# A change to a kernel

A Trainium2 kernel in Tile for eight cores. Each change is traced through the code before it is run; then its result is given, and at the end why.

## The inputs

From the reference program:

~~~python
kernel_name = 'mk_prb_d1_jaxref_r4_2d08ed'
~~~

The reference program's inputs, by name, type and shape, before any split over the cores:

~~~text
L0_attn_x: bfloat16 [4, 1024, 256]
L0_attn_conv_w: bfloat16 [256, 1, 4]
L0_attn_conv_b: bfloat16 [256]
L0_attn_Wd: bfloat16 [256, 256]
L0_attn_bd: bfloat16 [256]
L0_attn_Wb: bfloat16 [16, 256]
L0_attn_Wc: bfloat16 [16, 256]
L0_attn_log_a: bfloat16 [256, 16]
L0_attn_Wg: bfloat16 [256, 256]
L0_attn_bg: bfloat16 [256]
L0_attn_Wo: bfloat16 [256, 256]
L0_attn_bo: bfloat16 [256]
L0_ffn_kernel: bfloat16 [256, 256]
L0_ffn_bias: bfloat16 [256]
L0_ffn_a: bfloat16 [256, 16]
L0_ffn_b: bfloat16 [16, 256]
~~~

## The kernel

This version passes the check below.

~~~python
import numpy as np
import ml_dtypes
from concourse import bass, mybir
from concourse.libnrt import (
    PhysicalAddress,
    get_dma_mask_from_physical,
    logical_to_physical_core_id,
)
F32 = mybir.dt.float32
BF16 = mybir.dt.bfloat16
ACT = mybir.ActivationFunctionType
ALU = mybir.AluOpType
AX = mybir.AxisListType
P = 128
D = 256
N = 16
T = 1024
CH = 256
NCH = T // CH
G = 16
GB = 4
TPC = CH // P
GT = G // GB
W = CH + 2
MAGIC = 12582912.0
def input_shard_spec():
    half = ("hbm",)
    return {
        "L0_attn_x": (("core_a", "core_b"), None, None),
        "L0_attn_Wd": ("hbm", None),
        "L0_attn_bd": ("hbm",),
        "L0_attn_log_a": ("hbm", None),
        "L0_attn_Wg": ("hbm", None),
        "L0_attn_bg": ("hbm",),
    }
def _mask(src_phys, dst_phys, count, taken):
    free = get_dma_mask_from_physical(src_phys, dst_phys) & ~taken
    mine = [e for e in range(16) if free >> e & 1][:count]
    assert len(mine) == count
    return sum(1 << e for e in mine)
def _arm_info(arm):
    slot = arm.node_id_4
    lg = arm.logical
    chip = lg - lg % 8
    phys = [logical_to_physical_core_id(chip + r, slot, trn_type="TRN2") for r in range(8)]
    return lg % 8, phys
def _send(nc, cc, arm, targets, sem, src_of, dst_of, count=None):
    me, phys = _arm_info(arm)
    taken = 0
    transfers = []
    per = count or 16 // len(targets(me))
    order = sorted(targets(me), key=lambda r: get_dma_mask_from_physical(phys[me], phys[r]).bit_count())
    for r in order:
        m = _mask(phys[me], phys[r], per, taken)
        taken |= m
        pa = PhysicalAddress.from_phys(phys[r], node_id=arm.node_id_4)
        transfers.append(
            bass.RemoteDMATransfer(
                dma_engine_mask=m,
                srcs=[src_of(me, r)],
                dsts=[bass.Dst(dst_of(me, r), rid=pa.rid, pnc=pa.pnc, write_sem=sem.sem)],
                alu_op=bass.HOSTGEN_ALU_COPY,
            )
        )
    cc.remote_dma_fused(transfers)
def kernel(tc, ins, outs):
    import contextlib
    nc = tc.nc
    x = ins["L0_attn_x"]
    out = outs[0]
    pool_eng = mybir.EngineType.Pool
    E = mybir.EngineType
    eye_np = np.eye(P, dtype=ml_dtypes.bfloat16)
    ef_np = np.zeros((P, G * P + 248), dtype=ml_dtypes.bfloat16)
    for j in range(G * P):
        ef_np[j // N, j] = 1
    for k in range(P):
        ef_np[k, G * P + 120 + k // N] = 1
    eye_d = nc.inline_tensor(eye_np, name="eye_c")
    ef_d = nc.inline_tensor(ef_np, name="ef_c")
    with contextlib.ExitStack() as st:
        const = st.enter_context(tc.tile_pool(name="const", bufs=1))
        ps = st.enter_context(tc.tile_pool(name="ps", bufs=4, space=bass.MemoryType.PSUM))
        ps_y = st.enter_context(tc.tile_pool(name="psy", bufs=2, space=bass.MemoryType.PSUM))
        ps_o = st.enter_context(tc.tile_pool(name="pso", bufs=2, space=bass.MemoryType.PSUM))
        def ctile(shape, dtype, name):
            return const.tile(shape, dtype, name=name)
        zbuf = ctile([P, NCH, 2, P], BF16, "zbuf")
        gbuf = ctile([P, NCH, 8, D], BF16, "gbuf")
        nc.gpsimd.memset(gbuf[:].rearrange("p a b c -> p (a b c)").bitcast(F32), 0.0)
        cc = st.enter_context(
            tc.collective(replica_groups=[list(range(8))], shared_outs=[zbuf[:], gbuf[:]], sems=2 * NCH)
        )
        st.enter_context(tc.manual_schedule(engines={E.Activation, E.DVE, E.Pool, E.PE, E.SP}))
        nc.scalar.preload_act_table_set("natural_log_exp_and_others")
        xs = ctile([P, T // P, D], BF16, "xs")
        xv = x[0].rearrange("(j p) d -> p j d", p=P)
        nc.sync.dma_start(out=xs[:, 0:2, :], in_=xv[:, 0:2, :])
        ident = ctile([P, P], BF16, "ident")
        nc.scalar.dma_start(out=ident[:], in_=eye_d[:, :])
        cw = ctile([P, 2, 4], BF16, "cw")
        nc.scalar.dma_start(out=cw[:], in_=ins["L0_attn_conv_w"].rearrange("(h p) o k -> p h (o k)", p=P))
        nc.sync.dma_start(out=xs[:, 2:5, :], in_=xv[:, 2:5, :])
        nc.sync.dma_start(out=xs[:, 5:8, :], in_=xv[:, 5:8, :])
        cbt = ctile([P, 2], BF16, "cbt")
        nc.scalar.dma_start(out=cbt[:], in_=ins["L0_attn_conv_b"].rearrange("(h p) -> p h", p=P))
        wd = ctile([P, D], BF16, "wd")
        nc.sync.dma_start(out=wd[:], in_=ins["L0_attn_Wd"][:, :])
        wbc = ctile([2 * N, D], BF16, "wbc")
        nc.scalar.dma_start(out=wbc[0:N, :], in_=ins["L0_attn_Wb"][:, :])
        nc.sync.dma_start(out=wbc[N : 2 * N, :], in_=ins["L0_attn_Wc"][:, :])
        kern = ctile([P, 2, D], BF16, "kern")
        nc.gpsimd.dma_start(out=kern[:], in_=ins["L0_ffn_kernel"].rearrange("(h p) f -> p h f", p=P))
        bdg = ctile([P, 2], BF16, "bdg")
        nc.gpsimd.dma_start(out=bdg[:, 0:1], in_=ins["L0_attn_bd"].rearrange("(p o) -> p o", o=1))
        nc.gpsimd.dma_start(out=bdg[:, 1:2], in_=ins["L0_attn_bg"].rearrange("(p o) -> p o", o=1))
        la = ctile([G, P], BF16, "la")
        nc.sync.dma_start(out=la[:], in_=ins["L0_attn_log_a"].rearrange("(g e) n -> g (e n)", g=G))
        ef = ctile([P, G * P + 248], BF16, "ef")
        nc.sync.dma_start(out=ef[:], in_=ef_d[:, :])
        wg = ctile([P, D], BF16, "wg")
        nc.sync.dma_start(out=wg[:], in_=ins["L0_attn_Wg"][:, :])
        wo = ctile([P, 2, D], BF16, "wo")
        nc.sync.dma_start(out=wo[:], in_=ins["L0_attn_Wo"].rearrange("(h p) f -> p h f", p=P))
        fa = ctile([P, 2, N], BF16, "fa")
        nc.sync.dma_start(out=fa[:], in_=ins["L0_ffn_a"].rearrange("(h p) r -> p h r", p=P))
        fb = ctile([N, D], BF16, "fb")
        nc.sync.dma_start(out=fb[:], in_=ins["L0_ffn_b"][:, :])
        brow = ctile([2, 2, D], BF16, "brow")
        nc.sync.dma_start(
            out=brow[0:1], in_=ins["L0_ffn_bias"].rearrange("(o d) -> o d", o=1).unsqueeze(1).to_broadcast([1, 2, D])
        )
        nc.sync.dma_start(
            out=brow[1:2], in_=ins["L0_attn_bo"].rearrange("(o d) -> o d", o=1).unsqueeze(1).to_broadcast([1, 2, D])
        )
        par_s = nc.sync.partition_id() % 2
        par_v = nc.vector.partition_id() % 2
        par_p = nc.gpsimd.partition_id() % 2
        xres = ctile([P, NCH, D], BF16, "xres")
        xr4 = x[0].rearrange("(c q p) d -> q p c d", c=NCH, q=2)
        nc.sync.dma_start(out=xres[:], in_=xr4[bass.ds(par_s, 1)].squeeze(0))
        epst = ctile([P, 1], F32, "epst")
        nc.vector.memset(epst[:], 1e-5)
        xnT = ctile([P, 2, T + 4], BF16, "xnT")
        nc.vector.memset(xnT[:, :, 0:4], 0.0)
        ones2 = ctile([2, P], BF16, "ones2")
        nc.vector.memset(ones2[:], 1.0)
        ones1 = ctile([1, P], BF16, "ones1")
        nc.vector.memset(ones1[:], 1.0)
        NB = 8
        das, bts, hts, hcs = [], [], [], []
        for k in range(NB):
            da = ctile([P, GB, W], BF16, f"da{k}")
            nc.gpsimd.memset(da[:, :, 0:2], 0.0)
            das.append(da)
            bt = ctile([P, GB, W], BF16, f"bt{k}")
            nc.gpsimd.memset(bt[:, :, 0:2], 0.0)
            bts.append(bt)
        for k in range(4):
            hts.append(ctile([P, GB, W], BF16, f"ht{k}"))
            hcs.append(ctile([P, GB, CH], BF16, f"hc{k}"))
        urs = [ctile([P, GB, CH], BF16, f"ur{k}") for k in range(NCH * GT)]
        stats = ctile([P, T // P, 6], F32, "stats")
        mv = ctile([P, T // P, 2], F32, "mv")
        rstd = ctile([P, T // P], F32, "rstd")
        xn = ctile([P, T // P, D], BF16, "xn")
        def ln_stats(j):
            nc.vector.bn_stats(stats[:, j, :], xs[:, j, :])
            nc.vector.bn_aggr(mv[:, j, :], stats[:, j, :])
        def ln_rstd(j0, j1):
            nc.scalar.activation(rstd[:, j0:j1], mv[:, j0:j1, 1], ACT.Ln, bias=epst[:, 0:1])
            nc.scalar.activation(rstd[:, j0:j1], rstd[:, j0:j1], ACT.Exp, scale=-0.5)
        def ln_apply(j):
            nc.vector.tensor_scalar(
                xn[:, j, :], xs[:, j, :], mv[:, j, 0:1], rstd[:, j : j + 1], ALU.subtract, ALU.mult
            )
        def ptile():
            return ps.tile([P, 1024], BF16, name="pt", tag="ps")
        def pf32(name):
            return ps.tile([P, 512], F32, name=name, tag="ps")
        def xn_transpose(j0, j1, h, pt, o):
            for k, j in enumerate(range(j0, j1)):
                nc.tensor.transpose(pt[:, o + k * P : o + (k + 1) * P], xn[:, j, h * P : (h + 1) * P], ident[:])
        for j in (0, 1):
            ln_stats(j)
        ln_rstd(0, 2)
        cwd = ctile([P, 2, 4, P], BF16, "cwd")
        cwf = ctile([P, 2, 4], F32, "cwf")
        nc.gpsimd.tensor_copy(cwf[:], cw[:])
        for h in range(2):
            for k in range(4):
                nc.gpsimd.tensor_scalar(cwd[:, h, k, :], ident[:], cwf[:, h, k : k + 1], None, ALU.mult)
        cb = ctile([P, 2], F32, "cb")
        nc.gpsimd.tensor_copy(cb[:], cbt[:])
        bd = ctile([P, 2], F32, "bd")
        nc.gpsimd.tensor_copy(bd[:], bdg[:])
        nc.gpsimd.tensor_scalar(bd[:, 1:2], bd[:, 1:2], 0.5, None, ALU.mult)
        ln_stats(2)
        for j in (0, 1):
            ln_apply(j)
        pt = ptile()
        for h in range(2):
            xn_transpose(0, 2, h, pt, h * CH)
        nc.scalar.copy(xnT[:, 1, 4 : 4 + CH], pt[:, CH : 2 * CH])
        nc.vector.tensor_copy(xnT[:, 0, 4 : 4 + CH], pt[:, 0:CH])
        xc = ctile([P, 2, T], BF16, "xc")
        def conv(h, c0, c1, pc):
            for k in range(4):
                nc.tensor.matmul(
                    pc, cwd[:, h, k, :], xnT[:, h, 1 + k + c0 : 1 + k + c1], start=(k == 0), stop=(k == 3)
                )
        for j in range(3, 8):
            ln_stats(j)
        ln_rstd(2, 8)
        for h in range(2):
            pc = pf32("pc")
            conv(h, 0, CH, pc[:, 0:CH])
            nc.scalar.activation(xc[:, h, 0:CH], pc[:, 0:CH], ACT.Silu, bias=cb[:, h : h + 1])
        wT = ctile([P, 2, 2, P], BF16, "wT")
        wbcT = ctile([P, 2, 2, 8, N], BF16, "wbcT")
        pt = ptile()
        for h in range(2):
            nc.tensor.transpose(pt[:, h * P : (h + 1) * P], wd[:, h * P : (h + 1) * P], ident[:])
        for h in range(2):
            nc.tensor.transpose(pt[:, 256 + h * 32 : 288 + h * 32], wbc[:, h * P : (h + 1) * P], ident[0:32, 0:32])
        nc.vector.tensor_copy(wT[:, 0].rearrange("p b c -> p (b c)"), pt[:, 0 : 2 * P])
        for i in range(2):
            for h in range(2):
                nc.vector.tensor_copy(
                    wbcT[:, i, h],
                    pt[:, 256 + h * 32 + i * N : 256 + h * 32 + (i + 1) * N].unsqueeze(1).to_broadcast([P, 8, N]),
                )
        dt = ctile([P, T], BF16, "dt")
        u = ctile([P, T], BF16, "u")
        brep = ctile([P, T], BF16, "brep")
        crep = ctile([P, T], BF16, "crep")
        def delta(c0, c1):
            pd = pf32("pd")
            for h in range(2):
                nc.tensor.matmul(pd[:, 0 : c1 - c0], wT[:, 0, h, :], xc[:, h, c0:c1], start=(h == 0), stop=(h == 1))
            nc.scalar.activation(dt[:, c0:c1], pd[:, 0 : c1 - c0], ACT.Softplus, bias=bd[:, 0:1])
        def umul(c0, c1):
            nc.vector.tensor_tensor(
                u[:, c0:c1], dt[:, c0:c1], xc[:, bass.ds(par_v, 1), c0:c1].squeeze(1), ALU.mult
            )
        def proj(i, c0, c1, copy):
            pb = pf32("pb")
            for h in range(2):
                nc.tensor.matmul(
                    pb[:, 0 : c1 - c0], wbcT[:, i, h].rearrange("p a b -> p (a b)"), xc[:, h, c0:c1],
                    start=(h == 0), stop=(h == 1),
                )
            copy((brep, crep)[i][:, c0:c1], pb[:, 0 : c1 - c0])
        def spread(i):
            c, gb = divmod(i, GT)
            for k in range(GB):
                g = gb * GB + k
                nc.sync.dma_start(
                    out=urs[i][:, k, :],
                    in_=u[8 * g : 8 * g + 8, c * CH : (c + 1) * CH].unsqueeze(1).to_broadcast([8, N, CH]),
                )
        delta(0, CH)
        proj(0, 0, CH, nc.vector.tensor_copy)
        umul(0, CH)
        for i in range(GT):
            spread(i)
        proj(1, 0, CH, nc.vector.tensor_copy)
        for j in range(2, 8):
            ln_apply(j)
        for h in range(2):
            pt = ptile()
            xn_transpose(2, 8, h, pt, 0)
            nc.vector.tensor_copy(xnT[:, h, 4 + CH : 4 + T], pt[:, 0 : T - CH])
        pt = ptile()
        nc.tensor.transpose(pt[:, 0:G], la[:], ident[0:G, 0:G])
        acol = ctile([P, G], F32, "acol")
        nc.scalar.activation(acol[:], pt[:, 0:G], ACT.Exp)
        nc.vector.tensor_scalar(acol[:], acol[:], -1.0, None, ALU.mult)
        def decay(i):
            c, gb = divmod(i, GT)
            da = das[i % NB]
            for k2 in range(GB // 2):
                pdr = pf32("pdr")
                for k in range(2):
                    g = gb * GB + 2 * k2 + k
                    nc.tensor.matmul(
                        pdr[:, k * CH : (k + 1) * CH], ef[:, g * P : (g + 1) * P], dt[:, c * CH : (c + 1) * CH],
                        start=True, stop=True,
                    )
                for k in range(2):
                    g = gb * GB + 2 * k2 + k
                    nc.scalar.activation(
                        da[:, 2 * k2 + k, 2:W], pdr[:, k * CH : (k + 1) * CH], ACT.Exp, scale=acol[:, g : g + 1]
                    )
        def bmul(i, eng):
            sl = slice(i // GT * CH, (i // GT + 1) * CH)
            eng.tensor_tensor(
                bts[i % NB][:, :, 2:W], urs[i][:], brep[:, sl].unsqueeze(1).to_broadcast([P, GB, CH]), ALU.mult
            )
        def scan(i):
            ht = hts[i % 4]
            nc.vector.tensor_tensor_scan(
                ht[:].rearrange("p g t -> p (g t)"), das[i % NB][:].rearrange("p g t -> p (g t)"),
                bts[i % NB][:].rearrange("p g t -> p (g t)"), 0.0, ALU.mult, ALU.add,
            )
            if i + GT < NCH * GT:
                nc.vector.tensor_copy(bts[(i + GT) % NB][:, :, 1], ht[:, :, W - 1])
        def cmul(i, eng):
            sl = slice(i // GT * CH, (i // GT + 1) * CH)
            eng.tensor_tensor(
                hcs[i % 4][:], hts[i % 4][:, :, 2:W], crep[:, sl].unsqueeze(1).to_broadcast([P, GB, CH]), ALU.mult
            )
        pys = {}
        def reduce(i):
            c, gb = divmod(i, GT)
            if gb == 0:
                pys[c] = ps_y.tile([P, CH], F32, name="py", tag="py")
            for k in range(GB):
                g = gb * GB + k
                nc.tensor.matmul(
                    pys[c][:], ef[:, G * P + 120 - 8 * g : G * P + 248 - 8 * g], hcs[i % 4][:, k, :],
                    start=(g == 0), stop=(g == G - 1),
                )
        for i in range(2):
            decay(i)
        pcs = []
        for h in range(2):
            pc = ps_o.tile([P, 512], F32, name="pcb", tag="po")
            conv(h, CH, 3 * CH, pc[:])
            pcs.append(pc)
        for i in range(2, GT):
            decay(i)
        bmul(0, nc.vector)
        scan(0)
        cmul(0, nc.gpsimd)
        bmul(1, nc.vector)
        scan(1)
        cmul(1, nc.gpsimd)
        for h in range(2):
            nc.scalar.activation(xc[:, h, CH : 3 * CH], pcs[h][:], ACT.Silu, bias=cb[:, h : h + 1])
        pc = pf32("pc")
        for h in range(2):
            conv(h, 3 * CH, T, pc[:, h * CH : (h + 1) * CH])
            nc.scalar.activation(xc[:, h, 3 * CH : T], pc[:, h * CH : (h + 1) * CH], ACT.Silu, bias=cb[:, h : h + 1])
        delta(CH, 3 * CH)
        delta(3 * CH, T)
        reduce(0)
        bmul(2, nc.vector)
        scan(2)
        cmul(2, nc.gpsimd)
        bmul(3, nc.vector)
        umul(CH, 3 * CH)
        umul(3 * CH, T)
        for i in range(GT, NCH * GT):
            spread(i)
        proj(0, CH, 3 * CH, nc.scalar.copy)
        decay(GT)
        proj(1, CH, 3 * CH, nc.scalar.copy)
        decay(GT + 1)
        reduce(1)
        scan(3)
        cmul(3, nc.gpsimd)
        proj(0, 3 * CH, T, nc.scalar.copy)
        proj(1, 3 * CH, T, nc.scalar.copy)
        reduce(2)
        gate = ctile([P, T], F32, "gate")
        pt = ptile()
        for h in range(2):
            nc.tensor.transpose(pt[:, h * P : (h + 1) * P], wg[:, h * P : (h + 1) * P], ident[:])
        nc.scalar.copy(wT[:, 1].rearrange("p b c -> p (b c)"), pt[:, 0 : 2 * P])
        for c in range(2):
            pg = pf32("pg")
            for h in range(2):
                nc.tensor.matmul(
                    pg[:], wT[:, 1, h, :], xnT[:, h, 4 + c * 512 : 4 + (c + 1) * 512], start=(h == 0), stop=(h == 1)
                )
            nc.scalar.activation(gate[:, c * 512 : (c + 1) * 512], pg[:], ACT.Tanh, bias=bd[:, 1:2], scale=0.5)
        amax = ctile([P, 1], BF16, "amax")
        nc.vector.tensor_reduce(amax[:], kern[:].rearrange("p a b -> p (a b)"), AX.X, ALU.max, apply_absolute_value=True)
        pt = ptile()
        nc.tensor.transpose(pt[0:1, 0:P], amax[:], ident[:])
        am1 = ctile([1, 1], BF16, "am1")
        nc.vector.tensor_reduce(am1[:], pt[0:1, 0:P], AX.X, ALU.max)
        pm = pf32("pm")
        nc.tensor.matmul(pm[:, 0:1], ones1[:], am1[:], start=True, stop=True)
        sc = ctile([P, 1], F32, "sc")
        nc.vector.tensor_scalar(sc[:], pm[:, 0:1], float(np.float32(1.0) / np.float32(7.0)), None, ALU.mult)
        isc = ctile([P, 1], F32, "isc")
        nc.vector.reciprocal(isc[:], sc[:])
        qf = ctile([P, 2, D], F32, "qf")
        nc.vector.tensor_scalar(qf[:], kern[:], isc[:, 0:1], None, ALU.mult)
        nc.vector.tensor_scalar(qf[:], qf[:], MAGIC, None, ALU.add)
        nc.vector.tensor_scalar(qf[:], qf[:], -MAGIC, -8.0, ALU.add, ALU.max)
        nc.vector.tensor_scalar(qf[:], qf[:], 7.0, sc[:, 0:1], ALU.min, ALU.mult)
        faT = ctile([N, 2, P], BF16, "faT")
        pt = ptile()
        for h in range(2):
            nc.tensor.transpose(pt[0:N, h * P : (h + 1) * P], fa[:, h, :], ident[:])
        nc.scalar.copy(faT[:].rearrange("p a b -> p (a b)"), pt[0:N, 0 : 2 * P])
        weff = ctile([P, 2, D], BF16, "weff")
        pl = pf32("pl")
        for h in range(2):
            nc.tensor.matmul(pl[:, h * D : (h + 1) * D], faT[:, h, :], fb[:], start=True, stop=True)
        nc.vector.tensor_tensor(weff[:].rearrange("p a b -> p (a b)"), pl[:], qf[:].rearrange("p a b -> p (a b)"), ALU.add)
        woT = ctile([P, 2, D], BF16, "woT")
        pt = ptile()
        for h in range(2):
            for e in range(2):
                nc.tensor.transpose(pt[:, h * D + e * P : h * D + (e + 1) * P], wo[:, e, h * P : (h + 1) * P], ident[:])
        nc.scalar.activation(woT[:].rearrange("p a b -> p (a b)"), pt[:, 0 : 2 * D], ACT.Copy, scale=0.5)
        xo = ctile([P, 2, NCH, P], BF16, "xo")
        xw = xnT[:, :, 4 : 4 + T].rearrange("p h (c q t) -> p h c q t", c=NCH, q=2)
        nc.gpsimd.tensor_copy(xo[:].unsqueeze(3), xw[:, :, :, bass.ds(par_p, 1), :])
        po = []
        for k in range(NCH // 2):
            o = ps_o.tile([P, 2, D], F32, name="po", tag="po")
            nc.tensor.matmul(
                o[:].rearrange("p a b -> p (a b)"), ones2[:], brow[:].rearrange("p a b -> p (a b)"),
                start=True, stop=False, skip_group_check=True,
            )
            for j in range(2):
                po.append(o[:, j, :])
                for h in range(2):
                    nc.tensor.matmul(
                        o[:, j, :], xo[:, h, 2 * k + j, :], weff[:, h, :], start=False, stop=False, skip_group_check=True
                    )
        z = ctile([P, T], BF16, "z")
        osb = ctile([P, NCH, D], BF16, "osb")
        ov = out.rearrange("b (c q p) d -> c q p b d", c=NCH, q=2)
        def zmul(c):
            sl = slice(c * CH, (c + 1) * CH)
            nc.vector.scalar_tensor_tensor(z[:, sl], gate[:, sl], 1.0, pys[c][:], ALU.add, ALU.mult)
        def zsend(c):
            for arm in tc.SwitchCoreId([pool_eng], n=512):
                _send(
                    nc, cc, arm,
                    lambda me: [me - me % 2, me - me % 2 + 1],
                    cc.sems[2 * c],
                    lambda me, r: z[:, c * CH + (r % 2) * P : c * CH + (r % 2 + 1) * P],
                    lambda me, r: zbuf[:, c, me % 2, :],
                )
            cc.wait_inc(cc.sems[2 * c], 16, acquire=[zbuf[:, c]])
        def omul(c):
            for h in range(2):
                nc.tensor.matmul(
                    po[c], zbuf[:, c, h, :], woT[:, h, :], start=False, stop=True, skip_group_check=True
                )
            nc.vector.tensor_tensor(osb[:, c], po[c], xres[:, c], ALU.add)
        def osend(c):
            for arm in tc.SwitchCoreId([pool_eng], n=512):
                _send(
                    nc, cc, arm,
                    lambda me: [me - me % 8],
                    cc.sems[2 * c + 1],
                    lambda me, r: osb[:, c],
                    lambda me, r: gbuf[:, c, me, :],
                    count=2,
                )
                if arm.logical % 8 == 0:
                    cc.wait_inc(cc.sems[2 * c + 1], 16, acquire=[gbuf[:, c]])
        def store(c):
            gv = gbuf[:, c].rearrange("p (b q) d -> p b q d", q=2)
            for q in range(2):
                (nc.sync, nc.scalar)[q if c == NCH - 1 else 0].dma_start(out=ov[c, q], in_=gv[:, :, q, :])
        NI = NCH * GT
        for i in range(GT, NI):
            if i + 2 < NI:
                decay(i + 2)
            bmul(i, nc.vector)
            scan(i)
            cmul(i, nc.vector if i == NI - 1 else nc.gpsimd)
            reduce(i - 1)
            c, r = divmod(i, GT)
            if c > 0 and r == 1:
                zmul(c - 1)
                zsend(c - 1)
            if c > 0 and r == 2:
                omul(c - 1)
                osend(c - 1)
            if c > 1 and r == 0:
                store(c - 2)
        reduce(NI - 1)
        zmul(NCH - 1)
        zsend(NCH - 1)
        store(NCH - 2)
        omul(NCH - 1)
        osend(NCH - 1)
        store(NCH - 1)
~~~

## The check

Each version is built for the chip and then run in the instruction-level simulator with its race detector on. The run must end, and the outputs must be finite and agree with the reference within bounds. A version can fail by a data race, a semaphore race, a deadlock, NaN or inf, wrong values, a read of memory that it has not written, or a refusal by the build. The simulator fills memory that was never written with NaN and refuses most reads of bytes that still belong to an earlier tile. Tile gives a tile its slot at its first write; tiles of one tag take their slots in the order in which the code first writes them, while other ready work may be reordered; a deadlock over slots is found when the kernel is built.

## Change 1, to the kernel above

~~~diff
--- before.py
+++ after.py
@@ -70,14 +70,12 @@
     out = outs[0]
     pool_eng = mybir.EngineType.Pool
     E = mybir.EngineType
-    eye_np = np.eye(P, dtype=ml_dtypes.bfloat16)
-    ef_np = np.zeros((P, G * P + 248), dtype=ml_dtypes.bfloat16)
-    for j in range(G * P):
-        ef_np[j // N, j] = 1
+    k_np = np.zeros((P, P + 248), dtype=ml_dtypes.bfloat16)
     for k in range(P):
-        ef_np[k, G * P + 120 + k // N] = 1
-    eye_d = nc.inline_tensor(eye_np, name="eye_c")
-    ef_d = nc.inline_tensor(ef_np, name="ef_c")
+        k_np[k, k] = 1
+        k_np[k, P + 120 + k // N] = 1
+    k_d = nc.inline_tensor(k_np, name="k_c")
+    ud = nc.dram_tensor("u_bounce", [NCH, 8, G, CH], BF16)
     with contextlib.ExitStack() as st:
         const = st.enter_context(tc.tile_pool(name="const", bufs=1))
         ps = st.enter_context(tc.tile_pool(name="ps", bufs=4, space=bass.MemoryType.PSUM))
@@ -87,58 +85,49 @@
             return const.tile(shape, dtype, name=name)
         zbuf = ctile([P, NCH, 2, P], BF16, "zbuf")
         gbuf = ctile([P, NCH, 8, D], BF16, "gbuf")
-        nc.gpsimd.memset(gbuf[:].rearrange("p a b c -> p (a b c)").bitcast(F32), 0.0)
-        cc = st.enter_context(
-            tc.collective(replica_groups=[list(range(8))], shared_outs=[zbuf[:], gbuf[:]], sems=2 * NCH)
-        )
         st.enter_context(tc.manual_schedule(engines={E.Activation, E.DVE, E.Pool, E.PE, E.SP}))
         nc.scalar.preload_act_table_set("natural_log_exp_and_others")
+        def ld(eng, shape, src, name, dst=None):
+            t = ctile(shape, BF16, name)
+            eng.dma_start(out=t[:] if dst is None else dst(t), in_=src)
+            return t
         xs = ctile([P, T // P, D], BF16, "xs")
         xv = x[0].rearrange("(j p) d -> p j d", p=P)
         nc.sync.dma_start(out=xs[:, 0:2, :], in_=xv[:, 0:2, :])
-        ident = ctile([P, P], BF16, "ident")
-        nc.scalar.dma_start(out=ident[:], in_=eye_d[:, :])
-        cw = ctile([P, 2, 4], BF16, "cw")
-        nc.scalar.dma_start(out=cw[:], in_=ins["L0_attn_conv_w"].rearrange("(h p) o k -> p h (o k)", p=P))
+        kst = ld(nc.scalar, [P, P + 248], k_d[:, :], "kst")
+        ident = kst[:, 0:P]
+        cw = ld(nc.scalar, [P, 2, 4], ins["L0_attn_conv_w"].rearrange("(h p) o k -> p h (o k)", p=P), "cw")
         nc.sync.dma_start(out=xs[:, 2:5, :], in_=xv[:, 2:5, :])
         nc.sync.dma_start(out=xs[:, 5:8, :], in_=xv[:, 5:8, :])
-        cbt = ctile([P, 2], BF16, "cbt")
-        nc.scalar.dma_start(out=cbt[:], in_=ins["L0_attn_conv_b"].rearrange("(h p) -> p h", p=P))
-        wd = ctile([P, D], BF16, "wd")
-        nc.sync.dma_start(out=wd[:], in_=ins["L0_attn_Wd"][:, :])
+        wd = ld(nc.sync, [P, D], ins["L0_attn_Wd"][:, :], "wd")
         wbc = ctile([2 * N, D], BF16, "wbc")
-        nc.scalar.dma_start(out=wbc[0:N, :], in_=ins["L0_attn_Wb"][:, :])
+        nc.sync.dma_start(out=wbc[0:N, :], in_=ins["L0_attn_Wb"][:, :])
         nc.sync.dma_start(out=wbc[N : 2 * N, :], in_=ins["L0_attn_Wc"][:, :])
-        kern = ctile([P, 2, D], BF16, "kern")
-        nc.gpsimd.dma_start(out=kern[:], in_=ins["L0_ffn_kernel"].rearrange("(h p) f -> p h f", p=P))
+        la = ld(nc.sync, [G, P], ins["L0_attn_log_a"].rearrange("(g e) n -> g (e n)", g=G), "la")
+        cbt = ld(nc.gpsimd, [P, 2], ins["L0_attn_conv_b"].rearrange("(h p) -> p h", p=P), "cbt")
         bdg = ctile([P, 2], BF16, "bdg")
         nc.gpsimd.dma_start(out=bdg[:, 0:1], in_=ins["L0_attn_bd"].rearrange("(p o) -> p o", o=1))
         nc.gpsimd.dma_start(out=bdg[:, 1:2], in_=ins["L0_attn_bg"].rearrange("(p o) -> p o", o=1))
-        la = ctile([G, P], BF16, "la")
-        nc.sync.dma_start(out=la[:], in_=ins["L0_attn_log_a"].rearrange("(g e) n -> g (e n)", g=G))
-        ef = ctile([P, G * P + 248], BF16, "ef")
-        nc.sync.dma_start(out=ef[:], in_=ef_d[:, :])
-        wg = ctile([P, D], BF16, "wg")
-        nc.sync.dma_start(out=wg[:], in_=ins["L0_attn_Wg"][:, :])
-        wo = ctile([P, 2, D], BF16, "wo")
-        nc.sync.dma_start(out=wo[:], in_=ins["L0_attn_Wo"].rearrange("(h p) f -> p h f", p=P))
-        fa = ctile([P, 2, N], BF16, "fa")
-        nc.sync.dma_start(out=fa[:], in_=ins["L0_ffn_a"].rearrange("(h p) r -> p h r", p=P))
-        fb = ctile([N, D], BF16, "fb")
-        nc.sync.dma_start(out=fb[:], in_=ins["L0_ffn_b"][:, :])
+        kern = ld(nc.sync, [P, 2, D], ins["L0_ffn_kernel"].rearrange("(h p) f -> p h f", p=P), "kern")
+        wg = ld(nc.sync, [P, D], ins["L0_attn_Wg"][:, :], "wg")
+        wo = ld(nc.sync, [P, 2, D], ins["L0_attn_Wo"].rearrange("(h p) f -> p h f", p=P), "wo")
+        fa = ld(nc.sync, [P, 2, N], ins["L0_ffn_a"].rearrange("(h p) r -> p h r", p=P), "fa")
+        fb = ld(nc.sync, [N, D], ins["L0_ffn_b"][:, :], "fb")
         brow = ctile([2, 2, D], BF16, "brow")
-        nc.sync.dma_start(
-            out=brow[0:1], in_=ins["L0_ffn_bias"].rearrange("(o d) -> o d", o=1).unsqueeze(1).to_broadcast([1, 2, D])
-        )
-        nc.sync.dma_start(
-            out=brow[1:2], in_=ins["L0_attn_bo"].rearrange("(o d) -> o d", o=1).unsqueeze(1).to_broadcast([1, 2, D])
-        )
+        for k, nm in enumerate(("L0_ffn_bias", "L0_attn_bo")):
+            nc.sync.dma_start(
+                out=brow[k : k + 1], in_=ins[nm].rearrange("(o d) -> o d", o=1).unsqueeze(1).to_broadcast([1, 2, D])
+            )
         par_s = nc.sync.partition_id() % 2
         par_v = nc.vector.partition_id() % 2
         par_p = nc.gpsimd.partition_id() % 2
         xres = ctile([P, NCH, D], BF16, "xres")
         xr4 = x[0].rearrange("(c q p) d -> q p c d", c=NCH, q=2)
         nc.sync.dma_start(out=xres[:], in_=xr4[bass.ds(par_s, 1)].squeeze(0))
+        nc.gpsimd.memset(gbuf[:].rearrange("p a b c -> p (a b c)").bitcast(F32), 0.0)
+        cc = st.enter_context(
+            tc.collective(replica_groups=[list(range(8))], shared_outs=[zbuf[:], gbuf[:]], sems=2 * NCH)
+        )
         epst = ctile([P, 1], F32, "epst")
         nc.vector.memset(epst[:], 1e-5)
         xnT = ctile([P, 2, T + 4], BF16, "xnT")
@@ -148,17 +137,14 @@
         ones1 = ctile([1, P], BF16, "ones1")
         nc.vector.memset(ones1[:], 1.0)
         NB = 8
-        das, bts, hts, hcs = [], [], [], []
-        for k in range(NB):
-            da = ctile([P, GB, W], BF16, f"da{k}")
-            nc.gpsimd.memset(da[:, :, 0:2], 0.0)
-            das.append(da)
-            bt = ctile([P, GB, W], BF16, f"bt{k}")
-            nc.gpsimd.memset(bt[:, :, 0:2], 0.0)
-            bts.append(bt)
-        for k in range(4):
-            hts.append(ctile([P, GB, W], BF16, f"ht{k}"))
-            hcs.append(ctile([P, GB, CH], BF16, f"hc{k}"))
+        da_all = ctile([P, NB, GB, W], BF16, "da")
+        bt_all = ctile([P, NB, GB, W], BF16, "bt")
+        for t in (da_all, bt_all):
+            nc.gpsimd.memset(t[:, :, :, 0:2], 0.0)
+        das = [da_all[:, k] for k in range(NB)]
+        bts = [bt_all[:, k] for k in range(NB)]
+        hts = [ctile([P, GB, W], BF16, f"ht{k}") for k in range(4)]
+        hcs = [ctile([P, GB, CH], BF16, f"hc{k}") for k in range(4)]
         urs = [ctile([P, GB, CH], BF16, f"ur{k}") for k in range(NCH * GT)]
         stats = ctile([P, T // P, 6], F32, "stats")
         mv = ctile([P, T // P, 2], F32, "mv")
@@ -180,16 +166,16 @@
             return ps.tile([P, 512], F32, name=name, tag="ps")
         def xn_transpose(j0, j1, h, pt, o):
             for k, j in enumerate(range(j0, j1)):
-                nc.tensor.transpose(pt[:, o + k * P : o + (k + 1) * P], xn[:, j, h * P : (h + 1) * P], ident[:])
+                nc.tensor.transpose(pt[:, o + k * P : o + (k + 1) * P], xn[:, j, h * P : (h + 1) * P], ident)
         for j in (0, 1):
             ln_stats(j)
         ln_rstd(0, 2)
-        cwd = ctile([P, 2, 4, P], BF16, "cwd")
-        cwf = ctile([P, 2, 4], F32, "cwf")
-        nc.gpsimd.tensor_copy(cwf[:], cw[:])
-        for h in range(2):
-            for k in range(4):
-                nc.gpsimd.tensor_scalar(cwd[:, h, k, :], ident[:], cwf[:, h, k : k + 1], None, ALU.mult)
+        esel = ctile([P, G * P], BF16, "esel")
+        for k in range(2):
+            nc.gpsimd.tensor_copy(
+                esel[:, k * 1024 : (k + 1) * 1024].rearrange("p (a b) -> p a b", b=N),
+                ident[:, k * 64 : (k + 1) * 64].unsqueeze(2).to_broadcast([P, 64, N]),
+            )
         cb = ctile([P, 2], F32, "cb")
         nc.gpsimd.tensor_copy(cb[:], cbt[:])
         bd = ctile([P, 2], F32, "bd")
@@ -202,6 +188,12 @@
         for h in range(2):
             xn_transpose(0, 2, h, pt, h * CH)
         nc.scalar.copy(xnT[:, 1, 4 : 4 + CH], pt[:, CH : 2 * CH])
+        cwd = ctile([P, 2, 4, P], BF16, "cwd")
+        cwf = ctile([P, 2, 4], F32, "cwf")
+        nc.vector.tensor_copy(cwf[:], cw[:])
+        for h in range(2):
+            for k in range(4):
+                nc.vector.tensor_scalar(cwd[:, h, k, :], ident, cwf[:, h, k : k + 1], None, ALU.mult)
         nc.vector.tensor_copy(xnT[:, 0, 4 : 4 + CH], pt[:, 0:CH])
         xc = ctile([P, 2, T], BF16, "xc")
         def conv(h, c0, c1, pc):
@@ -212,17 +204,20 @@
         for j in range(3, 8):
             ln_stats(j)
         ln_rstd(2, 8)
+        wT = ctile([P, 2, 2, P], BF16, "wT")
+        wbcT = ctile([P, 2, 2, 8, N], BF16, "wbcT")
+        acol = ctile([P, G], F32, "acol")
+        pt = ptile()
+        for h in range(2):
+            nc.tensor.transpose(pt[:, h * P : (h + 1) * P], wd[:, h * P : (h + 1) * P], ident)
+        for h in range(2):
+            nc.tensor.transpose(pt[:, 256 + h * 32 : 288 + h * 32], wbc[:, h * P : (h + 1) * P], ident[0:32, 0:32])
+        nc.tensor.transpose(pt[:, 320 : 320 + G], la[:], ident[0:G, 0:G])
+        nc.scalar.activation(acol[:], pt[:, 320 : 320 + G], ACT.Exp)
         for h in range(2):
             pc = pf32("pc")
             conv(h, 0, CH, pc[:, 0:CH])
             nc.scalar.activation(xc[:, h, 0:CH], pc[:, 0:CH], ACT.Silu, bias=cb[:, h : h + 1])
-        wT = ctile([P, 2, 2, P], BF16, "wT")
-        wbcT = ctile([P, 2, 2, 8, N], BF16, "wbcT")
-        pt = ptile()
-        for h in range(2):
-            nc.tensor.transpose(pt[:, h * P : (h + 1) * P], wd[:, h * P : (h + 1) * P], ident[:])
-        for h in range(2):
-            nc.tensor.transpose(pt[:, 256 + h * 32 : 288 + h * 32], wbc[:, h * P : (h + 1) * P], ident[0:32, 0:32])
         nc.vector.tensor_copy(wT[:, 0].rearrange("p b c -> p (b c)"), pt[:, 0 : 2 * P])
         for i in range(2):
             for h in range(2):
@@ -230,6 +225,7 @@
                     wbcT[:, i, h],
                     pt[:, 256 + h * 32 + i * N : 256 + h * 32 + (i + 1) * N].unsqueeze(1).to_broadcast([P, 8, N]),
                 )
+        nc.vector.tensor_scalar(acol[:], acol[:], -1.0, None, ALU.mult)
         dt = ctile([P, T], BF16, "dt")
         u = ctile([P, T], BF16, "u")
         brep = ctile([P, T], BF16, "brep")
@@ -259,34 +255,33 @@
                     out=urs[i][:, k, :],
                     in_=u[8 * g : 8 * g + 8, c * CH : (c + 1) * CH].unsqueeze(1).to_broadcast([8, N, CH]),
                 )
-        delta(0, CH)
-        proj(0, 0, CH, nc.vector.tensor_copy)
-        umul(0, CH)
-        for i in range(GT):
-            spread(i)
-        proj(1, 0, CH, nc.vector.tensor_copy)
-        for j in range(2, 8):
-            ln_apply(j)
-        for h in range(2):
-            pt = ptile()
-            xn_transpose(2, 8, h, pt, 0)
-            nc.vector.tensor_copy(xnT[:, h, 4 + CH : 4 + T], pt[:, 0 : T - CH])
-        pt = ptile()
-        nc.tensor.transpose(pt[:, 0:G], la[:], ident[0:G, 0:G])
-        acol = ctile([P, G], F32, "acol")
-        nc.scalar.activation(acol[:], pt[:, 0:G], ACT.Exp)
-        nc.vector.tensor_scalar(acol[:], acol[:], -1.0, None, ALU.mult)
+        def bounce(c):
+            nc.sync.dma_start(
+                out=ud[c].rearrange("e g t -> g e t"), in_=u[:, c * CH : (c + 1) * CH]
+            )
+        def spread2(i):
+            c, gb = divmod(i, GT)
+            nc.sync.dma_start(
+                out=urs[i][:].rearrange("p k t -> p (k t)"),
+                in_=ud[c, :, gb * GB : (gb + 1) * GB, :]
+                .rearrange("e k t -> e (k t)").unsqueeze(1).to_broadcast([8, N, GB * CH]),
+            )
+        def gsel(g):
+            return esel[:, g * P : (g + 1) * P]
+        def replicate(src, i, k2, name):
+            c, gb = divmod(i, GT)
+            pr = pf32(name)
+            for k in range(2):
+                nc.tensor.matmul(
+                    pr[:, k * CH : (k + 1) * CH], gsel(gb * GB + 2 * k2 + k), src[:, c * CH : (c + 1) * CH],
+                    start=True, stop=True,
+                )
+            return pr
         def decay(i):
-            c, gb = divmod(i, GT)
+            gb = i % GT
             da = das[i % NB]
             for k2 in range(GB // 2):
-                pdr = pf32("pdr")
-                for k in range(2):
-                    g = gb * GB + 2 * k2 + k
-                    nc.tensor.matmul(
-                        pdr[:, k * CH : (k + 1) * CH], ef[:, g * P : (g + 1) * P], dt[:, c * CH : (c + 1) * CH],
-                        start=True, stop=True,
-                    )
+                pdr = replicate(dt, i, k2, "pdr")
                 for k in range(2):
                     g = gb * GB + 2 * k2 + k
                     nc.scalar.activation(
@@ -297,133 +292,172 @@
             eng.tensor_tensor(
                 bts[i % NB][:, :, 2:W], urs[i][:], brep[:, sl].unsqueeze(1).to_broadcast([P, GB, CH]), ALU.mult
             )
+        def bmul_ps(i):
+            sl = slice(i // GT * CH, (i // GT + 1) * CH)
+            for k2 in range(GB // 2):
+                pu = replicate(u, i, k2, "pu")
+                nc.vector.tensor_tensor(
+                    bts[i % NB][:, 2 * k2 : 2 * k2 + 2, 2:W], pu[:].rearrange("p (k t) -> p k t", k=2),
+                    brep[:, sl].unsqueeze(1).to_broadcast([P, 2, CH]), ALU.mult,
+                )
         def scan(i):
-            ht = hts[i % 4]
             nc.vector.tensor_tensor_scan(
-                ht[:].rearrange("p g t -> p (g t)"), das[i % NB][:].rearrange("p g t -> p (g t)"),
-                bts[i % NB][:].rearrange("p g t -> p (g t)"), 0.0, ALU.mult, ALU.add,
-            )
+                hts[i % 4][:].rearrange("p g t -> p (g t)"), das[i % NB].rearrange("p g t -> p (g t)"),
+                bts[i % NB].rearrange("p g t -> p (g t)"), 0.0, ALU.mult, ALU.add,
+            )
+        def carry(i):
             if i + GT < NCH * GT:
-                nc.vector.tensor_copy(bts[(i + GT) % NB][:, :, 1], ht[:, :, W - 1])
-        def cmul(i, eng):
+                nc.vector.tensor_copy(bts[(i + GT) % NB][:, :, 1], hts[i % 4][:, :, W - 1])
+        def cmul(i, eng, k0=0, k1=GB):
             sl = slice(i // GT * CH, (i // GT + 1) * CH)
             eng.tensor_tensor(
-                hcs[i % 4][:], hts[i % 4][:, :, 2:W], crep[:, sl].unsqueeze(1).to_broadcast([P, GB, CH]), ALU.mult
+                hcs[i % 4][:, k0:k1], hts[i % 4][:, k0:k1, 2:W],
+                crep[:, sl].unsqueeze(1).to_broadcast([P, k1 - k0, CH]), ALU.mult,
             )
         pys = {}
-        def reduce(i):
+        def reduce(i, k0=0, k1=GB):
             c, gb = divmod(i, GT)
-            if gb == 0:
+            if gb == 0 and k0 == 0:
                 pys[c] = ps_y.tile([P, CH], F32, name="py", tag="py")
-            for k in range(GB):
+            for k in range(k0, k1):
                 g = gb * GB + k
                 nc.tensor.matmul(
-                    pys[c][:], ef[:, G * P + 120 - 8 * g : G * P + 248 - 8 * g], hcs[i % 4][:, k, :],
+                    pys[c][:], kst[:, P + 120 - 8 * g : P + 248 - 8 * g], hcs[i % 4][:, k, :],
                     start=(g == 0), stop=(g == G - 1),
                 )
-        for i in range(2):
-            decay(i)
+        delta(0, CH)
+        proj(0, 0, CH, nc.vector.tensor_copy)
+        proj(1, 0, CH, nc.vector.tensor_copy)
+        for j in range(2, 8):
+            ln_apply(j)
+        for h in range(2):
+            pt = ptile()
+            xn_transpose(2, 8, h, pt, 0)
+            nc.vector.tensor_copy(xnT[:, h, 4 + CH : 4 + T], pt[:, 0 : T - CH])
+        umul(0, CH)
+        spread(2)
+        spread(3)
+        amax = ctile([P, 1], BF16, "amax")
+        nc.vector.tensor_reduce(amax[:], kern[:].rearrange("p a b -> p (a b)"), AX.X, ALU.max, apply_absolute_value=True)
+        bmul_ps(0)
+        decay(0)
+        bmul_ps(1)
+        decay(1)
+        decay(2)
         pcs = []
         for h in range(2):
             pc = ps_o.tile([P, 512], F32, name="pcb", tag="po")
             conv(h, CH, 3 * CH, pc[:])
             pcs.append(pc)
-        for i in range(2, GT):
-            decay(i)
-        bmul(0, nc.vector)
+            if h == 0:
+                decay(3)
+        pc2 = pf32("pc")
+        for h in range(2):
+            conv(h, 3 * CH, T, pc2[:, h * CH : (h + 1) * CH])
         scan(0)
         cmul(0, nc.gpsimd)
-        bmul(1, nc.vector)
-        scan(1)
-        cmul(1, nc.gpsimd)
-        for h in range(2):
-            nc.scalar.activation(xc[:, h, CH : 3 * CH], pcs[h][:], ACT.Silu, bias=cb[:, h : h + 1])
-        pc = pf32("pc")
-        for h in range(2):
-            conv(h, 3 * CH, T, pc[:, h * CH : (h + 1) * CH])
-            nc.scalar.activation(xc[:, h, 3 * CH : T], pc[:, h * CH : (h + 1) * CH], ACT.Silu, bias=cb[:, h : h + 1])
-        delta(CH, 3 * CH)
-        delta(3 * CH, T)
-        reduce(0)
         bmul(2, nc.vector)
-        scan(2)
-        cmul(2, nc.gpsimd)
-        bmul(3, nc.vector)
-        umul(CH, 3 * CH)
-        umul(3 * CH, T)
-        for i in range(GT, NCH * GT):
-            spread(i)
-        proj(0, CH, 3 * CH, nc.scalar.copy)
-        decay(GT)
-        proj(1, CH, 3 * CH, nc.scalar.copy)
-        decay(GT + 1)
-        reduce(1)
-        scan(3)
-        cmul(3, nc.gpsimd)
-        proj(0, 3 * CH, T, nc.scalar.copy)
-        proj(1, 3 * CH, T, nc.scalar.copy)
-        reduce(2)
-        gate = ctile([P, T], F32, "gate")
+        carry(0)
         pt = ptile()
-        for h in range(2):
-            nc.tensor.transpose(pt[:, h * P : (h + 1) * P], wg[:, h * P : (h + 1) * P], ident[:])
-        nc.scalar.copy(wT[:, 1].rearrange("p b c -> p (b c)"), pt[:, 0 : 2 * P])
-        for c in range(2):
-            pg = pf32("pg")
-            for h in range(2):
-                nc.tensor.matmul(
-                    pg[:], wT[:, 1, h, :], xnT[:, h, 4 + c * 512 : 4 + (c + 1) * 512], start=(h == 0), stop=(h == 1)
-                )
-            nc.scalar.activation(gate[:, c * 512 : (c + 1) * 512], pg[:], ACT.Tanh, bias=bd[:, 1:2], scale=0.5)
-        amax = ctile([P, 1], BF16, "amax")
-        nc.vector.tensor_reduce(amax[:], kern[:].rearrange("p a b -> p (a b)"), AX.X, ALU.max, apply_absolute_value=True)
-        pt = ptile()
-        nc.tensor.transpose(pt[0:1, 0:P], amax[:], ident[:])
+        nc.tensor.transpose(pt[0:1, 0:P], amax[:], ident)
         am1 = ctile([1, 1], BF16, "am1")
         nc.vector.tensor_reduce(am1[:], pt[0:1, 0:P], AX.X, ALU.max)
         pm = pf32("pm")
         nc.tensor.matmul(pm[:, 0:1], ones1[:], am1[:], start=True, stop=True)
+        scan(1)
+        cmul(1, nc.gpsimd)
+        bmul(3, nc.vector)
+        carry(1)
         sc = ctile([P, 1], F32, "sc")
         nc.vector.tensor_scalar(sc[:], pm[:, 0:1], float(np.float32(1.0) / np.float32(7.0)), None, ALU.mult)
         isc = ctile([P, 1], F32, "isc")
         nc.vector.reciprocal(isc[:], sc[:])
+        for h in range(2):
+            nc.scalar.activation(xc[:, h, CH : 3 * CH], pcs[h][:], ACT.Silu, bias=cb[:, h : h + 1])
+        for h in range(2):
+            nc.scalar.activation(xc[:, h, 3 * CH : T], pc2[:, h * CH : (h + 1) * CH], ACT.Silu, bias=cb[:, h : h + 1])
+        delta(CH, 3 * CH)
+        delta(3 * CH, T)
+        proj(0, CH, 3 * CH, nc.scalar.copy)
+        scan(2)
+        cmul(2, nc.gpsimd)
+        reduce(0)
+        reduce(1)
+        carry(2)
+        scan(3)
+        cmul(3, nc.gpsimd)
+        umul(CH, 3 * CH)
+        umul(3 * CH, T)
+        for c in range(1, NCH):
+            bounce(c)
+        for i in range(GT + 2, NCH * GT):
+            spread2(i)
+        bmul_ps(GT)
+        decay(GT)
+        carry(3)
+        bmul_ps(GT + 1)
+        proj(1, CH, 3 * CH, nc.scalar.copy)
+        decay(GT + 1)
+        reduce(2)
+        proj(0, 3 * CH, T, nc.scalar.copy)
+        proj(1, 3 * CH, T, nc.scalar.copy)
+        gate = ctile([P, T], F32, "gate")
+        pt = ptile()
+        for h in range(2):
+            nc.tensor.transpose(pt[:, h * P : (h + 1) * P], wg[:, h * P : (h + 1) * P], ident)
+        nc.scalar.copy(wT[:, 1].rearrange("p b c -> p (b c)"), pt[:, 0 : 2 * P])
+        def gates(c):
+            pg = pf32("pg")
+            for h in range(2):
+                nc.tensor.matmul(
+                    pg[:], wT[:, 1, h, :], xnT[:, h, 4 + c * 512 : 4 + (c + 1) * 512], start=(h == 0), stop=(h == 1)
+                )
+            nc.scalar.activation(gate[:, c * 512 : (c + 1) * 512], pg[:], ACT.Tanh, bias=bd[:, 1:2], scale=0.5)
         qf = ctile([P, 2, D], F32, "qf")
-        nc.vector.tensor_scalar(qf[:], kern[:], isc[:, 0:1], None, ALU.mult)
-        nc.vector.tensor_scalar(qf[:], qf[:], MAGIC, None, ALU.add)
-        nc.vector.tensor_scalar(qf[:], qf[:], -MAGIC, -8.0, ALU.add, ALU.max)
-        nc.vector.tensor_scalar(qf[:], qf[:], 7.0, sc[:, 0:1], ALU.min, ALU.mult)
-        faT = ctile([N, 2, P], BF16, "faT")
-        pt = ptile()
-        for h in range(2):
-            nc.tensor.transpose(pt[0:N, h * P : (h + 1) * P], fa[:, h, :], ident[:])
-        nc.scalar.copy(faT[:].rearrange("p a b -> p (a b)"), pt[0:N, 0 : 2 * P])
-        weff = ctile([P, 2, D], BF16, "weff")
-        pl = pf32("pl")
-        for h in range(2):
-            nc.tensor.matmul(pl[:, h * D : (h + 1) * D], faT[:, h, :], fb[:], start=True, stop=True)
-        nc.vector.tensor_tensor(weff[:].rearrange("p a b -> p (a b)"), pl[:], qf[:].rearrange("p a b -> p (a b)"), ALU.add)
-        woT = ctile([P, 2, D], BF16, "woT")
-        pt = ptile()
-        for h in range(2):
-            for e in range(2):
-                nc.tensor.transpose(pt[:, h * D + e * P : h * D + (e + 1) * P], wo[:, e, h * P : (h + 1) * P], ident[:])
-        nc.scalar.activation(woT[:].rearrange("p a b -> p (a b)"), pt[:, 0 : 2 * D], ACT.Copy, scale=0.5)
+        nc.gpsimd.tensor_scalar(qf[:], kern[:], isc[:, 0:1], None, ALU.mult)
+        nc.gpsimd.tensor_scalar(qf[:], qf[:], MAGIC, None, ALU.add)
+        nc.gpsimd.tensor_scalar(qf[:], qf[:], -MAGIC, -8.0, ALU.add, ALU.max)
+        nc.gpsimd.tensor_scalar(qf[:], qf[:], 7.0, sc[:, 0:1], ALU.min, ALU.mult)
         xo = ctile([P, 2, NCH, P], BF16, "xo")
         xw = xnT[:, :, 4 : 4 + T].rearrange("p h (c q t) -> p h c q t", c=NCH, q=2)
         nc.gpsimd.tensor_copy(xo[:].unsqueeze(3), xw[:, :, :, bass.ds(par_p, 1), :])
+        faT = ctile([N, 2, P], BF16, "faT")
+        weff = ctile([P, 2, D], BF16, "weff")
+        woT = ctile([P, 2, D], BF16, "woT")
+        def ffn_transposes():
+            pt = ptile()
+            for h in range(2):
+                nc.tensor.transpose(pt[0:N, h * P : (h + 1) * P], fa[:, h, :], ident)
+            nc.scalar.copy(faT[:].rearrange("p a b -> p (a b)"), pt[0:N, 0 : 2 * P])
+            pt = ptile()
+            for h in range(2):
+                for e in range(2):
+                    nc.tensor.transpose(
+                        pt[:, h * D + e * P : h * D + (e + 1) * P], wo[:, e, h * P : (h + 1) * P], ident
+                    )
+            nc.scalar.activation(woT[:].rearrange("p a b -> p (a b)"), pt[:, 0 : 2 * D], ACT.Copy, scale=0.5)
+        def ffn_weights():
+            pl = pf32("pl")
+            for h in range(2):
+                nc.tensor.matmul(pl[:, h * D : (h + 1) * D], faT[:, h, :], fb[:], start=True, stop=True)
+            nc.vector.tensor_tensor(
+                weff[:].rearrange("p a b -> p (a b)"), pl[:], qf[:].rearrange("p a b -> p (a b)"), ALU.add
+            )
         po = []
-        for k in range(NCH // 2):
-            o = ps_o.tile([P, 2, D], F32, name="po", tag="po")
-            nc.tensor.matmul(
-                o[:].rearrange("p a b -> p (a b)"), ones2[:], brow[:].rearrange("p a b -> p (a b)"),
-                start=True, stop=False, skip_group_check=True,
-            )
-            for j in range(2):
-                po.append(o[:, j, :])
-                for h in range(2):
-                    nc.tensor.matmul(
-                        o[:, j, :], xo[:, h, 2 * k + j, :], weff[:, h, :], start=False, stop=False, skip_group_check=True
-                    )
+        def base():
+            for k in range(NCH // 2):
+                o = ps_o.tile([P, 2, D], F32, name="po", tag="po")
+                nc.tensor.matmul(
+                    o[:].rearrange("p a b -> p (a b)"), ones2[:], brow[:].rearrange("p a b -> p (a b)"),
+                    start=True, stop=False, skip_group_check=True,
+                )
+                for j in range(2):
+                    po.append(o[:, j, :])
+                    for h in range(2):
+                        nc.tensor.matmul(
+                            o[:, j, :], xo[:, h, 2 * k + j, :], weff[:, h, :],
+                            start=False, stop=False, skip_group_check=True,
+                        )
         z = ctile([P, T], BF16, "z")
         osb = ctile([P, NCH, D], BF16, "osb")
         ov = out.rearrange("b (c q p) d -> c q p b d", c=NCH, q=2)
@@ -454,23 +488,36 @@
                     cc.sems[2 * c + 1],
                     lambda me, r: osb[:, c],
                     lambda me, r: gbuf[:, c, me, :],
-                    count=2,
+                    count=8,
                 )
                 if arm.logical % 8 == 0:
-                    cc.wait_inc(cc.sems[2 * c + 1], 16, acquire=[gbuf[:, c]])
+                    cc.wait_inc(cc.sems[2 * c + 1], 64, acquire=[gbuf[:, c]])
         def store(c):
             gv = gbuf[:, c].rearrange("p (b q) d -> p b q d", q=2)
             for q in range(2):
                 (nc.sync, nc.scalar)[q if c == NCH - 1 else 0].dma_start(out=ov[c, q], in_=gv[:, :, q, :])
         NI = NCH * GT
+        on_pool = {8, 11, 13}
         for i in range(GT, NI):
             if i + 2 < NI:
                 decay(i + 2)
-            bmul(i, nc.vector)
             scan(i)
-            cmul(i, nc.vector if i == NI - 1 else nc.gpsimd)
+            if i + 2 in on_pool:
+                bmul(i + 2, nc.gpsimd)
+            if i < NI - 1:
+                cmul(i, nc.gpsimd)
+            if i + 2 < NI and i + 2 not in on_pool:
+                bmul(i + 2, nc.vector)
+            carry(i)
             reduce(i - 1)
             c, r = divmod(i, GT)
+            if i == GT:
+                gates(0)
+                ffn_transposes()
+            if i == GT + 1:
+                gates(1)
+                ffn_weights()
+                base()
             if c > 0 and r == 1:
                 zmul(c - 1)
                 zsend(c - 1)
@@ -479,7 +526,9 @@
                 osend(c - 1)
             if c > 1 and r == 0:
                 store(c - 2)
-        reduce(NI - 1)
+        for k in range(0, GB, 2):
+            cmul(NI - 1, nc.vector, k, k + 2)
+            reduce(NI - 1, k, k + 2)
         zmul(NCH - 1)
         zsend(NCH - 1)
         store(NCH - 2)
~~~

### Trace

1. The hunks, in order.
 - Constants: `eye_c`/`ef_c` become one `k_c` of width 376; DRAM tensor `ud` [4, 8, 16, 256] is new.
 - Loads: the `ld` helper and other queues; the `gbuf` memset and `tc.collective` move after the loads and inside `manual_schedule`.
 - `das`/`bts` become slices of `da_all`/`bt_all`.
 - `esel` is built on Pool; `cwd` moves to DVE.
 - `wd`, `wbc` and `la` transposes share one `pt`.
 - `bounce`, `spread2`, `replicate`, `bmul_ps` and `carry` are new; `cmul` and `reduce` take ranges.
 - Middle section: reordered; `qf` moves to Pool; gates, FFN weights and `base` move into the loop.
 - `osend`: `count=8`, wait 64. The loop issues `bmul` two trips ahead; the tail is split in two.

2. Are the new constants the same matrices? Old `ef_np[j // N, j] = 1`. New `esel` column k*1024 + a*16 + b takes `ident` column k*64 + a. With j = 1024k + 16a + b, j // 16 = 64k + a, so they are equal. `reduce` reads `kst[:, P + 120 - 8 * g : P + 248 - 8 * g]`: g=0 gives columns 248..376, which ends at the tile's width; g=15 gives 128..256, just past the identity. `ident` is now an access pattern, and every printed use drops `[:]` or slices it. No use of `ef` or `eye_d` remains.

3. Does the bounce keep the layout? `ud[c].rearrange("e g t -> g e t")` is [16, 8, 256] against `u` [128, 256]; row p = 8g+e goes to (e, g). `spread2` reads [8, 4, 256], merges k and t (strides 256 and 1), and broadcasts to [8, 16, 1024] against [128, 1024]. Row 16e+n, block k, receives u[8g+e], g = 4gb+k. The old spread put `u[8 * g + e]` on the same row. Unequal ranks with equal element counts were already used by `spread`. For i=6: c=1, gb=2, g=8..11. For i=15: c=3, gb=3, g=12..15. The destination's innermost run is 1024 bf16, contiguous.

4. Is the DRAM read ordered behind the DRAM write? Both are `nc.sync.dma_start`. The Trainium skill's DMA page says the same queue does not order a DMA that reads what an earlier one wrote; only the completion semaphore does. So the order must come from a generated wait on `ud`. `ud` is an `nc.dram_tensor`, not a pool tile, and no explicit wait is printed. Whether Tile's dependency tracking covers a named DRAM tensor is not decided by the printed lines. With tracking, the write for c precedes its reads in code order, each region is written once, and no write-after-read case exists. This remains the open risk.

5. Are the `urs` reads all fed? `spread` fills 2 and 3, read by `bmul(2)` and `bmul(3)`. `bmul_ps` covers 0, 1, 4 and 5 from PSUM. In the loop, i=4 issues `bmul(6)`, i=6 issues `bmul(8)` on Pool, i=13 issues `bmul(15)`; `spread2` fills 6..15. `urs[0,1,4,5]` are neither written nor read.

6. Scan state. Columns 0 and 1 of all eight slots are zeroed by the two memsets. `carry(0)` writes slot 4 column 1 before `scan(4)`; `carry(3)` comes after `bmul_ps(4)` and before the loop. `carry(4)` writes slot 0 after `scan(0)` and before `scan(8)`; `carry(11)` writes slot 7 before `scan(15)`. `bmul` writes only columns `2:W`. `hts[i % 4]` is read by `cmul(i)` and `carry(i)` before `scan(i+4)` in code order.

7. Could slots of tag `ps` (4 banks) lock? In code order the longest-held tile is `pc2`: after it come `pt` for amax and `pm`. That is at most three live; `pm` is read by `sc` and `pc2` by the Silus before `delta` needs a second new bank. At the first projections the shared `pt` and two `pc` make three, and `pt` is read before `pd`. Every other tile is read right after it is written. For `po`, both `pcs` are read before `base` takes two. For `py`, chunk 2 opens in `reduce(8)` at i=9, after `zmul(0)` at i=5. The bank total remains 4+2+2.

8. Accumulation bits. In `pc2`, h=1's start clears the bank's bits, but h=0's group is finished and its data stay. `replicate` uses single-matmul groups. The split tail `reduce(15, 0, 2)` then `(15, 2, 4)` keeps `pys[3]`, with stop only at g=15. `base` starts each bank once, and omuls add without start.

9. Operand legality. `bmul_ps` has one PSUM input (`pu`) and SBUF `brep`, which a Vector instruction may take. Pool `bmul`, `qf`, `xo` and `esel` touch SBUF only. The `qf` chain keeps fp32 between its separate instructions, so the MAGIC rounding survives the change of engine. `amax` is a max into bf16, as before.

10. Late consumers. `gates(0)` and `gates(1)` are issued at i=4 and 5; `zmul(0)` follows at the end of i=5. `base` fills `po` at i=5, and `omul(0)` runs at i=6. `faT` and `woT` come from `ffn_transposes` at i=4, `weff` at i=5 before `base`. `acol` is negated before the first `decay`. `crep` for chunks 1 to 3 is written before `cmul(4)`.

11. Semaphore counts. In `zsend`, 8 engines from each of two senders reach 16, so each engine adds one. In `osend`, 8 engines from eight cores make 64, matching `cc.wait_inc(..., 64, ...)` on core 0; other cores receive none. Each chunk has its own semaphore, so there is no mixed count. Can `_mask` find 8? `assert len(mine) == count` needs eight bits for every core to core 0. `zsend` shows sixteen disjoint only inside a pair; the helper's table is left out for the rest.

12. Does the later collective leave `gbuf` or `cc` exposed? The memset is still directly before `tc.collective` in code, and every send follows it. The Pool waits stand at the same places on every core, so peers reach matching sends; no circular wait appears. SBUF use falls with `ef` gone (4592 bytes) against `esel` (4096).

13. Forecast: indices, carries, slots and increments all close. The riskiest access is `spread2` reading `ud` behind `bounce`: the code order of `bounce(c)` before `spread2(i)` fixes the dependency, provided DRAM accesses are tracked. If they are not, a data race is the first failure; a failed mask assertion is the lesser alternative. No printed line establishes a fault, so a pass is the more likely result.

Verdict before the run: it passes the check (chance of passing: 71 in 100).

### Result

The version passed the check.

## Why change 1 passed

A near version read memory that it had not written, or went out of bounds:

~~~text
concourse.bass_interp.WorkerFailure: Worker process crashed during simulation: 5 (exit code 1), 6 (exit code 1), 7 (exit code 1)
Worker 5 raised RuntimeError: Attempt to read data for sbuf tensor gbuf_107 (id: 7) accessed memory that's uninitialized
(The other workers' errors are in this exception's `raised`, and on stderr.)
~~~

From that version to this one:

~~~diff
--- before.py
+++ after.py
@@ -86,7 +86,4 @@
         zbuf = ctile([P, NCH, 2, P], BF16, "zbuf")
         gbuf = ctile([P, NCH, 8, D], BF16, "gbuf")
-        cc = st.enter_context(
-            tc.collective(replica_groups=[list(range(8))], shared_outs=[zbuf[:], gbuf[:]], sems=2 * NCH)
-        )
         st.enter_context(tc.manual_schedule(engines={E.Activation, E.DVE, E.Pool, E.PE, E.SP}))
         nc.scalar.preload_act_table_set("natural_log_exp_and_others")
@@ -100,5 +97,5 @@
         kst = ld(nc.scalar, [P, P + 248], k_d[:, :], "kst")
         ident = kst[:, 0:P]
-        cw = ld(nc.gpsimd, [P, 2, 4], ins["L0_attn_conv_w"].rearrange("(h p) o k -> p h (o k)", p=P), "cw")
+        cw = ld(nc.scalar, [P, 2, 4], ins["L0_attn_conv_w"].rearrange("(h p) o k -> p h (o k)", p=P), "cw")
         nc.sync.dma_start(out=xs[:, 2:5, :], in_=xv[:, 2:5, :])
         nc.sync.dma_start(out=xs[:, 5:8, :], in_=xv[:, 5:8, :])
@@ -128,4 +125,8 @@
         xr4 = x[0].rearrange("(c q p) d -> q p c d", c=NCH, q=2)
         nc.sync.dma_start(out=xres[:], in_=xr4[bass.ds(par_s, 1)].squeeze(0))
+        nc.gpsimd.memset(gbuf[:].rearrange("p a b c -> p (a b c)").bitcast(F32), 0.0)
+        cc = st.enter_context(
+            tc.collective(replica_groups=[list(range(8))], shared_outs=[zbuf[:], gbuf[:]], sems=2 * NCH)
+        )
         epst = ctile([P, 1], F32, "epst")
         nc.vector.memset(epst[:], 1e-5)
~~~

The place where this version could most easily have broken is `gbuf`. Only the core with `arm.logical % 8 == 0` receives chunks there, but `store(c)` stands outside that arm, so every core reads all of `gbuf[:, c]` and sends it to `out`. On the other seven cores nothing but the memset ever writes those bytes. The line that keeps this right is `nc.gpsimd.memset(gbuf[:].rearrange("p a b c -> p (a b c)").bitcast(F32), 0.0)`, which the change moves below the loads but keeps directly before `tc.collective`.

The near version opens the collective early and has no such memset. Its workers 5, 6 and 7 crashed, and worker 5's message names the buffer: "Attempt to read data for sbuf tensor gbuf_107 (id: 7) accessed memory that's uninitialized". The read is likely one of the `store` DMAs, the only printed readers of `gbuf`. The rule comes from the check's text and the message: a version can fail by a read of memory that it has not written, and here such a read of an sbuf tensor was refused.

On core 0 the zeros must land before peers write. The memset precedes the collective's opening in code; how the opening orders peers is not printed. There `cc.wait_inc(cc.sems[2 * c + 1], 64, acquire=[gbuf[:, c]])` makes the stores wait for eight senders of eight engines.

On a chip. No chip run of this version is shown, and a pass in the simulator leaves that open.

The trace in hindsight. The forecast was right. Step 12 touches the deciding line, the memset kept before `tc.collective`, but never states that all cores run `store` while only core 0 receives, so the real risk closed only in part. Step 13's "riskiest access is `spread2` reading `ud`" is a different risk from the one the near run exposes. The pass settles for the simulator the doubts left open in steps 4 and 11: the DRAM order, and eight engines per route to core 0. Both rested on lines not printed. Step 7's count of three holds as an upper bound for `pc2`, the amax `pt` and `pm`: `pt` is read before `pm` is written. Step 12 is false in two places. The `cc.wait_inc` calls are not "Pool waits" at the same places on every core: as used here `cc.wait_inc` executes nothing on Pool and holds back later reads and writes of its `acquire=` buffer, and the one in `osend` stands in core 0's arm alone. Its SBUF sum leaves out `kst`: the 496 bytes that `esel` saves against `ef` are taken again by `kst` (752 bytes) in place of the old `ident` (256), so this swap saves nothing.

To carry over. When a buffer is filled by remote sends on one core only but read on every core, check that a local write covers it on the others, and that this write stays ahead of the collective when setup lines are moved.
